# A change to a kernel

A Trainium2 kernel in Tile for eight cores. Each change is traced through the code before it is run; then its result is given, and at the end why.

## The inputs

From the reference program:

~~~python
kernel_name = 'mk_xattn_ffn_d1_seqx_r8_b92c80'
~~~

The reference program's inputs, by name, type and shape, before any split over the cores:

~~~text
x: bfloat16 [64, 64, 256]
ctx_2048: bfloat16 [64, 64, 256]
L0_xattn_Wq: bfloat16 [256, 256]
L0_xattn_Wk: bfloat16 [64, 256]
L0_xattn_Wv: bfloat16 [64, 256]
L0_xattn_Wfc: bfloat16 [256, 256]
L0_xattn_bfc: bfloat16 [256]
L0_ffn_gate_w: bfloat16 [8, 256]
L0_ffn_w1: bfloat16 [8, 256, 352]
L0_ffn_w2: bfloat16 [8, 176, 256]
L0_ffn_sw1: bfloat16 [176, 256]
L0_ffn_sw2: bfloat16 [176, 256]
L0_ffn_sw3: bfloat16 [256, 176]
~~~

## The kernel

This version passes the check below. Lines that stand in the diff are not repeated here, as marked.

~~~python
# ... lines 1 to 6 stand in the diff
F32 = mybir.dt.float32
BF16 = mybir.dt.bfloat16
U32 = mybir.dt.uint32
ALU = mybir.AluOpType
ACT = mybir.ActivationFunctionType
AX = mybir.AxisListType
ENG = mybir.EngineType
EPS = 1e-5
def input_shard_spec():
    sh = (("core_a", "core_b", "hbm"), None, None)
    return {"x": sh, "ctx_2048": sh}
def kernel(tc, ins, outs):
    nc = tc.nc
    out = outs[0]
    V, S, T, G = nc.vector, nc.scalar, nc.tensor, nc.gpsimd
    p = np.arange(128)
    f32c = np.zeros((128, 16), np.float32)
# ... lines 24 to 30 stand in the diff
        wp = es.enter_context(tc.tile_pool(name="wp", bufs=1))
        ap_ = es.enter_context(tc.tile_pool(name="ap", bufs=1))
        hp_ = es.enter_context(tc.tile_pool(name="hp", bufs=2))
        ps = es.enter_context(tc.tile_pool(name="ps", bufs=1, space=bass.MemoryType.PSUM))
        def bs(name, shape=(128, 512), dt=F32):
            return ps.tile(list(shape), dt, name=name, tag="s", bufs=6)
        def bm(name, shape=(128, 512), dt=F32):
            return ps.tile(list(shape), dt, name=name, tag="m", bufs=2)
        recv = [ap_.tile([128, 8, 256], BF16, name=f"recv{c}") for c in range(4)]
        xs = ap_.tile([128, 4, 256], BF16, name="xs")
        cs = ap_.tile([128, 4, 256], BF16, name="cs")
        ident = cp.tile([128, 128], BF16, name="ident")
        fc = cp.tile([128, 16], F32, name="fc")
        wq = wp.tile([128, 2, 256], BF16, name="wq")
        wkv = wp.tile([128, 256], BF16, name="wkv")
        wfc = wp.tile([128, 2, 256], BF16, name="wfc")
        bfc = cp.tile([128, 256], BF16, name="bfc")
        gw = wp.tile([8, 256], BF16, name="gw")
        swa = wp.tile([128, 2, 256], BF16, name="swa")
        swb = wp.tile([112, 256], BF16, name="swb")
        sw3 = wp.tile([128, 2, 176], BF16, name="sw3")
        w1 = wp.tile([128, 8, 2, 352], BF16, name="w1")
        w2 = wp.tile([128, 11, 256], BF16, name="w2")
        w1p = wp.tile([128, 2, 2, 11, 8, 16], BF16, name="w1p")
# ... lines 55 to 99 stand in the diff
            rs2 = ap_.tile([128, 4], F32, name="rs2")
            def stats(c0, c1, src, mv, rs):
                for c in range(c0, c1):
                    st = hp_.tile([128, 6], F32, name="st")
                    V.bn_stats(out=st[:], in_=src[:, c, :])
                    V.bn_aggr(out=mv[:, c, :], in_=st[:])
                ve = hp_.tile([128, c1 - c0], F32, name="ve")
                V.tensor_scalar_add(ve[:], mv[:, c0:c1, 1], EPS)
                G.tensor_tensor(out=rs[:, c0:c1], in0=ve[:], in1=nhalf[:, 0:c1 - c0], op=ALU.pow)
            def norm(c, src, dst, mv, rs):
                V.tensor_scalar(out=dst[:, c, :], in0=src[:, c, :], scalar1=mv[:, c, 0:1], scalar2=rs[:, c:c + 1],
                                op0=ALU.subtract, op1=ALU.mult)
            ctxT = ap_.tile([128, 2, 512], BF16, name="ctxT")
            kT = ap_.tile([128, 2, 512], BF16, name="kT")
            km = ap_.tile([128, 2, 8, 4, 64], BF16, name="km")
            xn = ap_.tile([128, 4, 256], BF16, name="xn")
            xnT = ap_.tile([128, 2, 512], BF16, name="xnT")
            xT = ap_.tile([128, 2, 512], BF16, name="xT")
            qT = ap_.tile([128, 2, 512], BF16, name="qT")
            wkT = wp.tile([128, 2, 8, 4, 8], BF16, name="wkT")
            wvT = wp.tile([128, 2, 64], BF16, name="wvT")
            wqT = wp.tile([128, 2, 256], BF16, name="wqT")
            def transp(pt, src, c0, c1):
                for c in range(c0, c1):
                    for k in range(2):
                        T.transpose(pt[:, k, (c - c0) * 128:(c - c0 + 1) * 128],
                                    src[:, c, k * 128:(k + 1) * 128], ident[:])
            def ctx_t(c0, c1):
                n = (c1 - c0) * 128
                pt = bs("pctx", (128, 2, n), BF16)
                transp(pt, cs, c0, c1)
                S.copy(ctxT[:, :, c0 * 128:c1 * 128], pt[:])
            def kproj(c0, c1):
                n = (c1 - c0) * 128
                sl = slice(c0 * 128, c1 * 128)
                pk = bs("pk", (128, 2, n))
                for t in range(2):
                    for k in range(2):
# ... lines 138 to 160 stand in the diff
                transp(pt, xn, c0, c1)
                V.tensor_copy(xnT[:, :, c0 * 128:c1 * 128], pt[:])
            def qproj(c0, c1):
                n = (c1 - c0) * 128
                sl = slice(c0 * 128, c1 * 128)
                pq = bs("pq", (128, 2, n))
                for t in range(2):
                    for k in range(2):
                        T.matmul(pq[:, t, :], lhsT=wqT[:, k, t * 128:(t + 1) * 128], rhs=xnT[:, k, sl],
                                 start=(k == 0), stop=(k == 1))
                S.copy(qT[:, :, sl], pq[:])
            def x_t(c0, c1, eng):
                n = (c1 - c0) * 128
                pt = bm("pxT", (128, 2, n), BF16)
                transp(pt, xs, c0, c1)
                eng(xT[:, :, c0 * 128:c1 * 128], pt[:])
            isq = 1.0 / float(np.sqrt(8.0))
            PT = ap_.tile([128, 4, 4, 2, 2, 2, 64], BF16, name="PT")
            rec = ap_.tile([128, 4, 32], F32, name="rec")
            x2 = ap_.tile([128, 4, 256], F32, name="x2")
            x2n = ap_.tile([128, 4, 256], BF16, name="x2n")
            x2nT = ap_.tile([128, 2, 512], BF16, name="x2nT")
            tl = ap_.tile([128, 4, 8], F32, name="tl")
            wfcT = wp.tile([128, 2, 256], BF16, name="wfcT")
            gT = wp.tile([128, 2, 8], BF16, name="gT")
            bfcT = wp.tile([128, 2, 128], BF16, name="bfcT")
            gwh = wp.tile([128, 2, 8], BF16, name="gwh")
            gwl = wp.tile([128, 2, 8], BF16, name="gwl")
            sgn = wp.tile([128, 8], F32, name="sgn")
            sc = {}
            def scores(units):
                for u in units:
                    sc[u] = bs("sc", (128, 2, 2, 2, 64))
                for t in range(2):
                    for jh in range(2):
                        for b in range(2):
                            for u in units:
                                c, r = divmod(u, 4)
                                tok = c * 128 + b * 64
                                T.matmul(sc[u][:, t, jh, b, :],
                                         lhsT=km[32 * r:32 * r + 32, t, 2 * c + b, 2 * jh:2 * jh + 2, :].rearrange("p j q -> p (j q)"),
                                         rhs=qT[32 * r:32 * r + 32, t, tok:tok + 64], start=True, stop=True)
            def exps(units):
                for u in units:
                    c, r = divmod(u, 4)
                    S.activation(PT[:, c, r].rearrange("p t jh b q -> p (t jh b q)"),
                                 sc[u][:].rearrange("p t jh b q -> p (t jh b q)"), ACT.Exp, scale=isq)
            st_ = {}
            def pvs(c):
                po = bm("po", (128, 8, 2, 2, 9))
                for g in range(8):
                    for jh in range(2):
                        for b in range(2):
                            T.matmul(po[64 * b:64 * b + 64, g, jh], lhsT=PT[:, c, g % 4, g // 4, jh, b, :],
                                     rhs=vbd[:, 2 * c + b, g], start=True, stop=True)
                pov = po[:].rearrange("p g jh jp e -> p (g jh jp) e")
                V.reciprocal(rec[:, c, :], pov[:, :, 8])
                ao = hp_.tile([128, 32, 8], BF16, name="ao")
# ... lines 219 to 249 stand in the diff
                eng(x2nT[:, :, c * 128:(c + 1) * 128], p2[:])
            mx = ap_.tile([128, 4, 8], F32, name="mx")
            ix = ap_.tile([128, 4, 8], U32, name="ix")
            dd = ap_.tile([128, 4, 8], F32, name="dd")
            th = ap_.tile([128, 4, 8], F32, name="th")
            ee = ap_.tile([128, 4, 8], F32, name="ee")
            zz = ap_.tile([128, 4], F32, name="zz")
            tt = ap_.tile([128, 4], F32, name="tt")
            ixf = ap_.tile([128, 4, 2], F32, name="ixf")
            oh = ap_.tile([128, 2, 4, 8], F32, name="oh")
            cw = ap_.tile([128, 4, 8], F32, name="cw")
            cwx = ap_.tile([128, 4, 8, 16], BF16, name="cwx")
            cwb = ap_.tile([128, 512], BF16, name="cwb")
            def router1(c0, c1):
                n = c1 - c0
                cl = slice(c0, c1)
                for c in range(c0, c1):
                    V.max(mx[:, c, :], tl[:, c, :])
                    V.max_index(ix[:, c, :], mx[:, c, :], tl[:, c, :])
                V.tensor_tensor(out=dd[:, cl], in0=mx[:, cl], in1=mx[:, cl, 0:1].broadcast_to([128, n, 8]),
                                op=ALU.subtract)
                V.tensor_tensor(out=dd[:, cl], in0=dd[:, cl], in1=rs2[:, cl].unsqueeze(2).broadcast_to([128, n, 8]),
                                op=ALU.mult)
                S.activation(th[:, cl], dd[:, cl], ACT.Tanh, scale=0.5)
                V.tensor_copy(ixf[:, cl], ix[:, cl, 0:2])
                for k in range(2):
                    V.tensor_tensor(out=oh[:, k, cl], in0=ixf[:, cl, k:k + 1].broadcast_to([128, n, 8]),
                                    in1=fc[:, 4:12].unsqueeze(1).broadcast_to([128, n, 8]), op=ALU.is_equal)
            def router2(c0, c1):
                n = c1 - c0
                cl = slice(c0, c1)
                V.tensor_scalar(out=ee[:, cl], in0=th[:, cl], scalar1=-1.0, scalar2=1.0, op0=ALU.mult, op1=ALU.add)
                V.reciprocal(ee[:, cl], ee[:, cl])
                V.scalar_tensor_tensor(out=ee[:, cl], in0=th[:, cl], scalar=1.0, in1=ee[:, cl],
                                       op0=ALU.add, op1=ALU.mult)
                V.tensor_reduce(zz[:, cl], ee[:, cl], axis=AX.X, op=ALU.add)
                V.tensor_tensor(out=tt[:, cl], in0=ee[:, cl, 0], in1=ee[:, cl, 1], op=ALU.add)
                V.scalar_tensor_tensor(out=tt[:, cl], in0=zz[:, cl], scalar=1e-20, in1=tt[:, cl],
                                       op0=ALU.mult, op1=ALU.add)
                V.reciprocal(tt[:, cl], tt[:, cl])
                for k in range(2):
                    V.tensor_tensor(out=oh[:, k, cl], in0=oh[:, k, cl], in1=ee[:, cl, k:k + 1].broadcast_to([128, n, 8]),
                                    op=ALU.mult)
                V.tensor_tensor(out=cw[:, cl], in0=oh[:, 0, cl], in1=oh[:, 1, cl], op=ALU.add)
                for c in range(c0, c1):
                    V.tensor_scalar_mul(cwx[:, c], cw[:, c].unsqueeze(2).broadcast_to([128, 8, 16]), tt[:, c:c + 1])
                pcw = bm("pcw", (128, n * 128), BF16)
# ... lines 297 to 307 stand in the diff
                        l = w1p[:, k, w, t].rearrange("p e i -> p (e i)")
                    else:
                        l = swaT[:, w, k, :]
                    T.matmul(dst, lhsT=l, rhs=x2nT[:, k, sl], start=(k == 0), stop=(k == 1))
            def up(ts, c0, c1, pool_mul):
                n = (c1 - c0) * 128
                nt = len(ts)
                sl = slice(c0 * 128, c1 * 128)
                gu = bs("gu", (128, 2, nt, n))
                if ts == [12]:
                    for k in range(2):
                        T.matmul(gu[0:112, 0, 0, :], lhsT=swbT[:, k, :], rhs=x2nT[:, k, sl], start=(k == 0), stop=(k == 1))
                    sg = hp_.tile([128, nt, n], BF16, name="sg", bufs=4)
                    S.activation(sg[0:48], gu[0:48, 0], ACT.Silu)
                    V.tensor_tensor(out=hT[0:48, 12, sl], in0=sg[0:48, 0], in1=gu[64:112, 0, 0], op=ALU.mult)
                    return
                for w in range(2):
                    for i, t in enumerate(ts):
                        up_mm(gu[:, w, i, :], t, w, sl)
                sg = hp_.tile([128, nt, n], BF16, name="sg", bufs=4)
                S.activation(sg[:], gu[:, 0], ACT.Silu)
# ... lines 329 to 337 stand in the diff
                sl = slice(c * 128, (c + 1) * 128)
                r = w2[:, t, :] if t < 11 else (sw3aT[:] if t == 11 else sw3bT[:])
                T.matmul(py[:, ci, :], lhsT=hT[:, t, sl], rhs=r, start=first, stop=last)
            ov = out.rearrange("(r c b) s d -> c (b s) r d", r=8, c=4)
            def send(py, ci, c):
                V.tensor_tensor(out=recv[c][:, 0, :], in0=py[:, ci, :], in1=x2[:, c, :], op=ALU.add)
                for arm in tc.SwitchCoreId([ENG.Pool, ENG.SP], n=256):
                    rank = arm.logical % 8
                    if rank == 0:
                        if c == 0:
                            cc.wait_entry_barrier(synchronizes=[r[:] for r in recv])
                        cc.wait_inc(cc.sems[c], inc_total(arm), acquire=[recv[c][:]])
                        nc.sync.dma_start(out=ov[c], in_=recv[c][:])
                    else:
                        dst = PhysicalAddress.from_phys(
                            logical_to_physical_core_id(arm.logical - rank, arm.node_id_4), node_id=arm.node_id_4)
                        cc.remote_dma(recv[c][:, rank, :], recv[c][:, 0, :], remote_sem=cc.sems[c],
                                      pid=dst.pnc, routing_id=dst.rid,
# ... lines 356 to 364 stand in the diff
            for k in range(2):
                T.transpose(pkv[:, k, :], wkv[:, k * 128:(k + 1) * 128], ident[:])
# ... lines 367 to 527 stand in the diff
    d = logical_to_physical_core_id(base, arm.node_id_4)
    n = 0
    for r in range(1, 8):
        s = logical_to_physical_core_id(base + r, arm.node_id_4)
        n += bin(get_dma_mask_from_physical(s, d)).count("1")
    return n
~~~

## The check

Each version is built for the chip and then run in the instruction-level simulator with its race detector on. The run must end, and the outputs must be finite and agree with the reference within bounds. A version can fail by a data race, a semaphore race, a deadlock, NaN or inf, wrong values, a read of memory that it has not written, or a refusal by the build. The simulator fills memory that was never written with NaN and refuses most reads of bytes that still belong to an earlier tile. Tile gives a tile its slot at its first write; tiles of one tag take their slots in the order in which the code first writes them, while other ready work may be reordered; a deadlock over slots is found when the kernel is built.

## Change 1, to the kernel above

~~~diff
--- before.py
+++ after.py
@@ -1,6 +1,5 @@
 import contextlib
 import numpy as np
-import ml_dtypes
 import concourse.bass as bass
 from concourse import mybir
 from concourse.libnrt import logical_to_physical_core_id, PhysicalAddress, get_dma_mask_from_physical
@@ -24,7 +23,6 @@
     for j in range(4):
         f32c[:, j] = ((p % 32) // 8 == j)
     f32c[:, 4:12] = np.arange(8)[None, :]
-    ident_d = nc.inline_tensor(np.eye(128, dtype=ml_dtypes.bfloat16), "ident_c")
     f32c_d = nc.inline_tensor(f32c, "f32_c")
     with contextlib.ExitStack() as es:
         cp = es.enter_context(tc.tile_pool(name="cp", bufs=1))
@@ -55,45 +53,51 @@
         xv = ins["x"].rearrange("(c b) s d -> (b s) c d", b=2)
         cv = ins["ctx_2048"].rearrange("(c b) s d -> (b s) c d", b=2)
         es.enter_context(tc.manual_schedule(engines={ENG.PE, ENG.Activation, ENG.DVE, ENG.Pool, ENG.SP}))
+        def w1_load(e):
+            nc.sync.dma_start(out=w1[:, e:e + 2].rearrange("p e k n -> p (e k) n"),
+                              in_=ins["L0_ffn_w1"][e:e + 2].rearrange("e (k p) n -> p (e k) n", p=128))
         nc.sync.dma_start(out=xs[:, 0, :], in_=xv[:, 0, :])
-        nc.scalar.dma_start(out=ident[:], in_=ident_d[:, :])
         nc.scalar.dma_start(out=cs[:, 0, :], in_=cv[:, 0, :])
-        nc.sync.dma_start(out=wkv[0:64, :], in_=ins["L0_xattn_Wk"][:, :])
-        nc.sync.dma_start(out=wkv[64:128, :], in_=ins["L0_xattn_Wv"][:, :])
-        nc.scalar.dma_start(out=wq[:], in_=ins["L0_xattn_Wq"].rearrange("(t p) i -> p t i", p=128))
+        S.preload_act_table(ACT.Exp)
         nc.sync.dma_start(out=xs[:, 1, :], in_=xv[:, 1, :])
+        nc.scalar.dma_start(out=wkv[0:64, :], in_=ins["L0_xattn_Wk"][:, :])
+        nc.scalar.dma_start(out=wkv[64:128, :], in_=ins["L0_xattn_Wv"][:, :])
+        nc.sync.dma_start(out=wq[:], in_=ins["L0_xattn_Wq"].rearrange("(t p) i -> p t i", p=128))
         nc.scalar.dma_start(out=cs[:, 1, :], in_=cv[:, 1, :])
         nc.sync.dma_start(out=xs[:, 2:4, :], in_=xv[:, 2:4, :])
         nc.sync.dma_start(out=cs[:, 2:4, :], in_=cv[:, 2:4, :])
         nc.sync.dma_start(out=wfc[:], in_=ins["L0_xattn_Wfc"].rearrange("(t p) i -> p t i", p=128))
-        S.preload_act_table(ACT.Exp)
-        nc.gpsimd.dma_start(out=fc[:], in_=f32c_d[:, :])
-        nc.gpsimd.dma_start(out=gw[:], in_=ins["L0_ffn_gate_w"][:, :])
-        nc.gpsimd.dma_start(out=bfc[:], in_=ins["L0_xattn_bfc"][:].unsqueeze(0).broadcast_to([128, 256]))
+        nc.sync.dma_start(out=bfc[:], in_=ins["L0_xattn_bfc"][:].unsqueeze(0).broadcast_to([128, 256]))
         for e in range(0, 8, 2):
-            nc.sync.dma_start(out=w1[:, e:e + 2].rearrange("p e k n -> p (e k) n"),
-                              in_=ins["L0_ffn_w1"][e:e + 2].rearrange("e (k p) n -> p (e k) n", p=128))
-        nc.sync.dma_start(out=w2[:].rearrange("p t h -> p (t h)"),
-                          in_=ins["L0_ffn_w2"].rearrange("e (i t) h -> (e i) (t h)", t=11))
+            w1_load(e)
+        nc.sync.dma_start(out=gw[:], in_=ins["L0_ffn_gate_w"][:, :])
+        for e in range(8):
+            nc.sync.dma_start(out=w2[16 * e:16 * e + 16], in_=ins["L0_ffn_w2"][e].rearrange("(t i) h -> i t h", i=16))
         nc.sync.dma_start(out=swa[:, 0, :], in_=ins["L0_ffn_sw1"][0:128, :])
         nc.sync.dma_start(out=swa[:, 1, :], in_=ins["L0_ffn_sw2"][0:128, :])
         nc.sync.dma_start(out=sw3[:], in_=ins["L0_ffn_sw3"].rearrange("(t p) i -> p t i", p=128))
         nhalf = cp.tile([128, 4], F32, name="nhalf")
         avg = cp.tile([128, 128], BF16, name="avg")
         nones = cp.tile([128, 128], BF16, name="nones")
+        vbd = ap_.tile([128, 8, 8, 2, 9], BF16, name="vbd")
+        hT = ap_.tile([128, 13, 512], BF16, name="hT")
+        sw3bT = wp.tile([128, 256], BF16, name="sw3bT")
         G.memset(nhalf[:], -0.5)
-        vbd = ap_.tile([128, 8, 8, 2, 9], BF16, name="vbd")
-        G.memset(vbd[:], 0.0)
+        G.memset(ident[:], 0.0)
+        G.affine_select(out=ident[:], in_=ident[:], pattern=[[-1, 128]], base=0, channel_multiplier=1,
+                        compare_op=ALU.not_equal, fill=1.0)
+        nc.gpsimd.dma_start(out=fc[:], in_=f32c_d[:, :])
+        V.memset(vbd[:], 0.0)
         for jp in range(2):
-            G.memset(vbd[64 * jp:64 * jp + 64, :, :, jp, 8:9], 1.0)
-        G.memset(avg[:], 1.0 / 128)
-        G.memset(nones[:], -1.0)
-        G.memset(swb[:], 0.0)
-        nc.gpsimd.dma_start(out=swb[0:48, :], in_=ins["L0_ffn_sw1"][128:176, :])
-        nc.gpsimd.dma_start(out=swb[64:112, :], in_=ins["L0_ffn_sw2"][128:176, :])
-        with tc.collective(
-            replica_groups=[list(range(8))], shared_outs=[r[:] for r in recv], sems=4
-        ) as cc:
+            V.memset(vbd[64 * jp:64 * jp + 64, :, :, jp, 8:9], 1.0)
+        V.memset(avg[:], 1.0 / 128)
+        V.memset(nones[:], -1.0)
+        V.memset(swb[:], 0.0)
+        V.memset(hT[:, 12, :], 0.0)
+        V.memset(sw3bT[:], 0.0)
+        nc.sync.dma_start(out=swb[0:48, :], in_=ins["L0_ffn_sw1"][128:176, :])
+        nc.sync.dma_start(out=swb[64:112, :], in_=ins["L0_ffn_sw2"][128:176, :])
+        if True:
             mv1 = ap_.tile([128, 4, 2], F32, name="mv1")
             mv2 = ap_.tile([128, 4, 2], F32, name="mv2")
             rs1 = ap_.tile([128, 4], F32, name="rs1")
@@ -138,23 +142,23 @@
                         T.matmul(pk[:, t, :], lhsT=wkT[:, k, 4 * t:4 * t + 4].rearrange("p a b c -> p (a b c)"),
                                  rhs=ctxT[:, k, sl], start=(k == 0), stop=(k == 1))
                 S.copy(kT[:, :, sl], pk[:])
+            def kmask(c0, c1):
+                sl = slice(c0 * 128, c1 * 128)
                 nb = 2 * (c1 - c0)
-                for t in range(2):
-                    for j in range(4):
-                        V.tensor_scalar_mul(km[:, t, 2 * c0:2 * c1, j, :],
-                                            kT[:, t, sl].rearrange("p (b q) -> p b q", b=nb), fc[:, j:j + 1])
+                for j in range(4):
+                    V.tensor_scalar_mul(km[:, :, 2 * c0:2 * c1, j, :],
+                                        kT[:, :, sl].rearrange("p t (b q) -> p t b q", b=nb), fc[:, j:j + 1])
             def vproj(c0, c1):
-                nb = 2 * (c1 - c0)
-                pv = bs("pv", (128, nb, 64))
-                for b in range(nb):
-                    tok = c0 * 128 + b * 64
+                pv = bs("pv", (128, c1 - c0, 64))
+                for c in range(c0, c1):
+                    for k in range(2):
+                        T.matmul(pv[:, c - c0, :], lhsT=ctxT[:, k, c * 128:(c + 1) * 128],
+                                 rhs=wvT[:, k, :], start=(k == 0), stop=(k == 1))
+                vv = vbd[:].rearrange("p (c b) g jp e -> p c b g jp e", b=2)
+                for b in range(2):
                     for jp in range(2):
-                        for k in range(2):
-                            T.matmul(pv[64 * jp:64 * jp + 64, b, :], lhsT=ctxT[:, k, tok:tok + 64],
-                                     rhs=wvT[:, k, :], start=(k == 0), stop=(k == 1))
-                for jp in range(2):
-                    V.tensor_copy(vbd[64 * jp:64 * jp + 64, 2 * c0:2 * c1, :, jp, 0:8],
-                                  pv[64 * jp:64 * jp + 64].rearrange("p b (g d) -> p b g d", g=8))
+                        V.tensor_copy(vv[64 * jp:64 * jp + 64, c0:c1, b, :, jp, 0:8],
+                                      pv[64 * b:64 * b + 64].rearrange("p c (g d) -> p c g d", g=8))
             def xn_t(c0, c1):
                 n = (c1 - c0) * 128
                 pt = bs("pxn", (128, 2, n), BF16)
@@ -219,31 +223,38 @@
                 V.tensor_tensor(out=ao[:], in0=pov[:, :, 0:8],
                                 in1=rec[:, c, :].unsqueeze(2).broadcast_to([128, 32, 8]), op=ALU.mult)
                 st_[c] = ao
-            def tail1(c, eng):
+            aTs = ap_.tile([128, 4, 2, 128], BF16, name="aTs")
+            def tail_a(c, eng):
                 ao = st_[c]
                 pa = bm("pa", (128, 2, 128), BF16)
                 for k in range(2):
                     T.transpose(pa[:, k, :], ao[:, 16 * k:16 * k + 16].rearrange("p a d -> p (a d)"), ident[:])
-                aT = hp_.tile([128, 2, 128], BF16, name="aT")
-                eng(aT[:], pa[:])
-                px = bm("px", (128, 264))
-                T.matmul(px[:, 0:256], lhsT=avg[:], rhs=bfc[:], start=True, stop=False)
-                for k in range(2):
-                    T.matmul(px[:, 0:256], lhsT=aT[:, k, :], rhs=wfcT[:, k, :], start=False, stop=(k == 1))
-                sl = slice(c * 128, (c + 1) * 128)
-                for k in range(2):
-                    T.matmul(px[:, 256:264], lhsT=xT[:, k, sl], rhs=gT[:, k, :], start=(k == 0), stop=False)
-                for k in range(2):
-                    T.matmul(px[:, 256:264], lhsT=bfcT[:, k, :], rhs=gT[:, k, :], start=False, stop=False)
-                for k in range(2):
-                    T.matmul(px[:, 256:264], lhsT=aT[:, k, :], rhs=gwl[:, k, :], start=False, stop=False)
-                for k in range(2):
-                    T.matmul(px[:, 256:264], lhsT=aT[:, k, :], rhs=gwh[:, k, :], start=False, stop=(k == 1))
-                V.tensor_tensor(out=x2[:, c, :], in0=px[:, 0:256], in1=xs[:, c, :], op=ALU.add)
+                eng(aTs[:, c], pa[:])
+            def tail_b(c):
+                px = bm("px", (128, 256))
+                T.matmul(px[:], lhsT=avg[:], rhs=bfc[:], start=True, stop=False)
+                for k in range(2):
+                    T.matmul(px[:], lhsT=aTs[:, c, k, :], rhs=wfcT[:, k, :], start=False, stop=(k == 1))
+                V.tensor_tensor(out=x2[:, c, :], in0=px[:], in1=xs[:, c, :], op=ALU.add)
                 stats(c, c + 1, x2, mv2, rs2)
-                V.scalar_tensor_tensor(out=tl[:, c, :], in0=sgn[:], scalar=mv2[:, c, 0:1], in1=px[:, 256:264],
-                                       op0=ALU.mult, op1=ALU.add)
+            def tail_c(c):
                 norm(c, x2, x2n, mv2, rs2)
+            def logits(c0, c1):
+                pl = bm("pl", (128, 2, 8))
+                for c in range(c0, c1):
+                    sl = slice(c * 128, (c + 1) * 128)
+                    o = pl[:, c - c0, :]
+                    for k in range(2):
+                        T.matmul(o, lhsT=xT[:, k, sl], rhs=gT[:, k, :], start=(k == 0), stop=False)
+                    for k in range(2):
+                        T.matmul(o, lhsT=bfcT[:, k, :], rhs=gT[:, k, :], start=False, stop=False)
+                    for k in range(2):
+                        T.matmul(o, lhsT=aTs[:, c, k, :], rhs=gwl[:, k, :], start=False, stop=False)
+                    for k in range(2):
+                        T.matmul(o, lhsT=aTs[:, c, k, :], rhs=gwh[:, k, :], start=False, stop=(k == 1))
+                for c in range(c0, c1):
+                    V.scalar_tensor_tensor(out=tl[:, c, :], in0=sgn[:], scalar=mv2[:, c, 0:1], in1=pl[:, c - c0, :],
+                                           op0=ALU.mult, op1=ALU.add)
             def tail2(c, eng):
                 p2 = bm("p2", (128, 2, 128), BF16)
                 transp(p2, x2n, c, c + 1)
@@ -297,11 +308,9 @@
                 for c in range(c0, c1):
                     T.transpose(pcw[:, (c - c0) * 128:(c - c0 + 1) * 128], cwx[:, c].rearrange("p e i -> p (e i)"), ident[:])
                 S.copy(cwb[:, c0 * 128:c1 * 128], pcw[:])
-            hT = ap_.tile([128, 13, 512], BF16, name="hT")
             swaT = wp.tile([128, 2, 2, 128], BF16, name="swaT")
             swbT = wp.tile([128, 2, 112], BF16, name="swbT")
             sw3aT = wp.tile([128, 256], BF16, name="sw3aT")
-            sw3bT = wp.tile([128, 256], BF16, name="sw3bT")
             def up_mm(dst, t, w, sl):
                 for k in range(2):
                     if t < 11:
@@ -329,9 +338,12 @@
                 if ts[0] >= 11:
                     V.tensor_tensor(out=hT[:, ts[0], sl].unsqueeze(1), in0=sg[:], in1=gu[:, 1], op=ALU.mult)
                     return
-                hu = hp_.tile([128, nt, n], BF16, name="hu", bufs=4)
+                hu = hp_.tile([128, nt, n], BF16, name="hu", bufs=6)
                 V.tensor_tensor(out=hu[:], in0=sg[:], in1=gu[:, 1], op=ALU.mult)
-                eng = G if pool_mul else V
+                if pool_mul is None:
+                    return lambda: mul(ts, sl, nt, n, hu, G)
+                mul(ts, sl, nt, n, hu, G if pool_mul else V)
+            def mul(ts, sl, nt, n, hu, eng):
                 eng.tensor_tensor(out=hT[:, ts[0]:ts[0] + nt, sl], in0=hu[:],
                                   in1=cwb[:, sl].unsqueeze(1).broadcast_to([128, nt, n]), op=ALU.mult)
             def down(py, ci, c, t, first, last):
@@ -356,9 +368,32 @@
                                       dma_engine_mask=get_dma_mask_from_physical(arm.pa.phys, dst.phys))
             def w1_perm(e, k):
                 G.tensor_copy(w1p[:, k, :, :, e, :],
-                              w1[:, e, k, :].rearrange("p (w i t) -> p w t i", w=2, t=11))
-            G.memset(hT[:, 12, :], 0.0)
-            G.memset(sw3bT[:], 0.0)
+                              w1[:, e, k, :].rearrange("p (w t i) -> p w t i", w=2, t=11))
+            def gate_weights():
+                pg = bm("pg", (128, 2, 8 + 128), BF16)
+                for k in range(2):
+                    T.transpose(pg[:, k, 0:8], gw[:, k * 128:(k + 1) * 128], ident[0:8, 0:8])
+                for k in range(2):
+                    T.transpose(pg[:, k, 8:136], bfc[:, k * 128:(k + 1) * 128], ident[:])
+                V.tensor_copy(gT[:], pg[:, :, 0:8])
+                V.tensor_copy(bfcT[:], pg[:, :, 8:136])
+            def gate_fold():
+                pgw = bm("pgw", (128, 3, 8))
+                for k in range(2):
+                    for o in range(2):
+                        T.matmul(pgw[:, k, :], lhsT=wfc[:, o, k * 128:(k + 1) * 128], rhs=gT[:, o, :],
+                                 start=(o == 0), stop=(o == 1))
+                for k in range(2):
+                    T.matmul(pgw[:, 2, :], lhsT=nones[:], rhs=gT[:, k, :], start=(k == 0), stop=(k == 1))
+                V.tensor_copy(gwh[:], pgw[:, 0:2, :])
+                V.tensor_copy(sgn[:], pgw[:, 2, :])
+                V.tensor_tensor(out=gwl[:], in0=pgw[:, 0:2, :], in1=gwh[:], op=ALU.subtract)
+            def wT4(dst, src, name, eng):
+                pt = bs(name, (128, 2, 256), BF16)
+                for o in range(2):
+                    for k in range(2):
+                        T.transpose(pt[:, k, o * 128:(o + 1) * 128], src[:, o, k * 128:(k + 1) * 128], ident[:])
+                eng(dst, pt[:])
             pkv = bm("pkv", (128, 2, 128), BF16)
             stats(0, 1, xs, mv1, rs1)
             ctx_t(0, 1)
@@ -367,161 +402,149 @@
             for k in range(2):
                 V.tensor_copy(wkT[:, k], pkv[:, k, 0:64].rearrange("p (g d) -> p g d", g=8)
                               .unsqueeze(2).broadcast_to([128, 8, 4, 8]))
+            stats(1, 2, xs, mv1, rs1)
+            wT4(wqT[:], wq, "pwq", S.copy)
+            kproj(0, 1)
             norm(0, xs, xn, mv1, rs1)
-            pwq = bm("pwq", (128, 2, 256), BF16)
-            for o in range(2):
-                for k in range(2):
-                    T.transpose(pwq[:, k, o * 128:(o + 1) * 128], wq[:, o, k * 128:(k + 1) * 128], ident[:])
-            S.copy(wqT[:], pwq[:])
             xn_t(0, 1)
-            kproj(0, 1)
             qproj(0, 1)
-            V.tensor_copy(wvT[:], pkv[:, :, 64:128])
-            scores([0, 1, 2, 3])
-            stats(1, 2, xs, mv1, rs1)
+            kmask(0, 1)
             ctx_t(1, 2)
             norm(1, xs, xn, mv1, rs1)
+            scores([0, 1, 2, 3])
             xn_t(1, 2)
             kproj(1, 2)
+            exps([0])
             qproj(1, 2)
-            exps([0, 1])
-            vproj(0, 1)
+            exps([1])
+            kmask(1, 2)
+            V.tensor_copy(wvT[:], pkv[:, :, 64:128])
             scores([4, 5])
-            exps([2, 3])
             stats(2, 4, xs, mv1, rs1)
             ctx_t(2, 4)
+            exps([2, 3])
+            vproj(0, 2)
+            wT4(wfcT[:], wfc, "pwf", S.copy)
             norm(2, xs, xn, mv1, rs1)
             norm(3, xs, xn, mv1, rs1)
-            w1_perm(0, 0)
-            w1_perm(0, 1)
-            pwf = bm("pwf", (128, 2, 256), BF16)
-            for o in range(2):
-                for k in range(2):
-                    T.transpose(pwf[:, k, o * 128:(o + 1) * 128], wfc[:, o, k * 128:(k + 1) * 128], ident[:])
-            V.tensor_copy(wfcT[:], pwf[:])
-            x_t(0, 2, V.tensor_copy)
-            pg = bm("pg", (128, 2, 8 + 128), BF16)
-            for k in range(2):
-                T.transpose(pg[:, k, 0:8], gw[:, k * 128:(k + 1) * 128], ident[0:8, 0:8])
-            for k in range(2):
-                T.transpose(pg[:, k, 8:136], bfc[:, k * 128:(k + 1) * 128], ident[:])
-            V.tensor_copy(gT[:], pg[:, :, 0:8])
-            V.tensor_copy(bfcT[:], pg[:, :, 8:136])
-            pgw = bm("pgw", (128, 3, 8))
-            for k in range(2):
-                for o in range(2):
-                    T.matmul(pgw[:, k, :], lhsT=wfc[:, o, k * 128:(k + 1) * 128], rhs=gT[:, o, :],
-                             start=(o == 0), stop=(o == 1))
-            for k in range(2):
-                T.matmul(pgw[:, 2, :], lhsT=nones[:], rhs=gT[:, k, :], start=(k == 0), stop=(k == 1))
-            V.tensor_copy(gwh[:], pgw[:, 0:2, :])
-            V.tensor_tensor(out=gwl[:], in0=pgw[:, 0:2, :], in1=gwh[:], op=ALU.subtract)
-            V.tensor_copy(sgn[:], pgw[:, 2, :])
             xn_t(2, 4)
+            kproj(2, 4)
             exps([4])
-            kproj(2, 4)
             qproj(2, 4)
             exps([5])
             pvs(0)
-            vproj(1, 2)
-            scores([6, 7, 8, 9])
+            kmask(2, 4)
+            scores([6, 7])
+            tail_a(0, V.tensor_copy)
             exps([6, 7])
-            tail1(0, V.tensor_copy)
+            scores([8, 9])
+            tail_b(0)
+            scores([10, 11])
+            exps([8])
             pvs(1)
-            for e in (0, 1):
-                for k in range(2):
-                    if e:
-                        w1_perm(e, k)
+            tail_c(0)
+            exps([9])
+            scores([12, 13])
+            tail_a(1, V.tensor_copy)
             vproj(2, 4)
-            exps([8, 9])
-            scores([10, 11, 12, 13])
-            tail1(1, V.tensor_copy)
-            for e in (2, 3):
+            tail2(0, V.tensor_copy)
+            exps([10, 11])
+            tail_b(1)
+            cc = es.enter_context(tc.collective(
+                replica_groups=[list(range(8))], shared_outs=[r[:] for r in recv], sems=4))
+            for e in range(8):
                 for k in range(2):
                     w1_perm(e, k)
-            tail2(0, S.copy)
-            exps([10, 11])
+            scores([14, 15])
+            gate_weights()
+            tail_c(1)
+            tail2(1, V.tensor_copy)
+            x_t(0, 2, V.tensor_copy)
+            exps([12, 13])
+            gate_fold()
+            exps([14, 15])
+            S.preload_act_table(ACT.Silu)
+            logits(0, 2)
+            router1(0, 2)
+            A = (0, 2)
+            m0 = up([0], *A, None)
+            m1 = up([1], *A, None)
+            router2(0, 2)
+            m0()
+            m1()
             pvs(2)
-            router1(0, 2)
-            scores([14, 15])
-            tail2(1, S.copy)
-            exps([12, 13, 14, 15])
-            S.preload_act_table(ACT.Silu)
-            router2(0, 2)
-            for e in (4, 5, 6, 7):
-                for k in range(2):
-                    w1_perm(e, k)
-            A = (0, 2)
-            up([0], *A, True)
-            x_t(2, 4, S.copy)
-            up([1], *A, True)
+            up([2], *A, True)
+            up([3], *A, True)
+            tail_a(2, S.copy)
+            up([4], *A, True)
             pvs(3)
-            up([2], *A, True)
-            tail1(2, S.copy)
-            up([3], *A, True)
-            up([4], *A, True)
+            tail_b(2)
+            up([5], *A, True)
+            up([6], *A, True)
+            tail_c(2)
+            tail_a(3, S.copy)
+            up([7], *A, True)
+            tail_b(3)
             tail2(2, S.copy)
-            up([5], *A, True)
-            tail1(3, S.copy)
+            up([8], *A, True)
             pw1 = bm("pw1", (128, 512), BF16)
             for w in range(2):
                 for k in range(2):
                     T.transpose(pw1[:, w * 256 + k * 128:w * 256 + k * 128 + 128], swa[:, w, k * 128:(k + 1) * 128], ident[:])
             S.copy(swaT[:].rearrange("p w k o -> p (w k o)"), pw1[:])
-            up([6], *A, True)
+            tail_c(3)
+            up([9], *A, True)
             tail2(3, S.copy)
             pw2 = bm("pw2", (128, 2, 112), BF16)
             for k in range(2):
                 T.transpose(pw2[:, k, :], swb[:, k * 128:(k + 1) * 128], ident[0:112, 0:112])
             S.copy(swbT[:], pw2[:])
-            up([7], *A, True)
-            router1(2, 4)
+            up([10], *A, False)
+            x_t(2, 4, S.copy)
             pw3 = bm("pw3", (128, 2, 256), BF16)
             for t in range(2):
                 T.transpose(pw3[:, 0, t * 128:(t + 1) * 128], sw3[:, t, 0:128], ident[:])
                 T.transpose(pw3[0:48, 1, t * 128:(t + 1) * 128], sw3[:, t, 128:176], ident[:])
             S.copy(sw3aT[:], pw3[:, 0, :])
             S.copy(sw3bT[0:48], pw3[0:48, 1, :])
-            up([8], *A, True)
-            router2(2, 4)
-            up([9], *A, False)
-            up([10], *A, False)
             up([11], *A, False)
+            logits(2, 4)
             up([12], *A, False)
+            router1(2, 4)
             pyA = bm("pyA", (128, 2, 256))
             order = list(range(13))
             B = (2, 3)
             C = (3, 4)
-            pairs = [[0, 1], [2, 3], [4, 5], [6, 7], [8, 9], [10], [11], [12]]
+            pairs = [[11], [12], [0, 1], [2, 3], [4, 5], [6, 7], [8, 9], [10]]
             dn = [(ci, t) for ci in range(2) for t in order]
-            di = 0
-            for i, pr in enumerate(pairs):
-                up(pr, *B, i in (0, 2))
-                for _ in range(4):
-                    if di < len(dn):
-                        ci, t = dn[di]
+            def down_a(n):
+                for _ in range(n):
+                    if di[0] < len(dn):
+                        ci, t = dn[di[0]]
                         down(pyA, ci, ci, t, t == 0, t == 12)
                         if t == 12:
                             send(pyA, ci, ci)
-                        di += 1
-            while di < len(dn):
-                ci, t = dn[di]
-                down(pyA, ci, ci, t, t == 0, t == 12)
-                if t == 12:
-                    send(pyA, ci, ci)
-                di += 1
+                        di[0] += 1
+            di = [0]
+            for i, pr in enumerate(pairs):
+                if i == 2:
+                    router2(2, 4)
+                up(pr, *B, i in (2, 4))
+                down_a(4)
+            down_a(26)
             pyB = bm("pyB", (128, 1, 256))
-            dn = order[:]
+            od = [11, 12] + list(range(11))
+            dn2 = od[:]
             for i, pr in enumerate(pairs):
-                up(pr, *C, i in (0, 2))
+                up(pr, *C, i in (2, 4))
                 for _ in range(2):
-                    if dn:
-                        t = dn.pop(0)
-                        down(pyB, 0, 2, t, t == 0, t == 12)
+                    if dn2:
+                        t = dn2.pop(0)
+                        down(pyB, 0, 2, t, t == od[0], t == od[-1])
             send(pyB, 0, 2)
             pyC = bm("pyC", (128, 1, 256))
-            for t in order:
-                down(pyC, 0, 3, t, t == 0, t == 12)
+            for t in od:
+                down(pyC, 0, 3, t, t == od[0], t == od[-1])
             send(pyC, 0, 3)
 def inc_total(arm):
     base = arm.logical - arm.logical % 8
~~~

### Trace

1. The diff, in order.
 - Import of `ml_dtypes` and `ident_d` go; `ident` is now built on Pool.
 - The loads change queue and order; `w2` is loaded per expert with a new row split; `swb`, `vbd`, `avg`, `nones`, `hT[:, 12]` and `sw3bT` are cleared on Vector.
 - `with tc.collective` becomes `if True:`, and `cc` is entered later through `es`.
 - `kproj` splits off `kmask`; `vproj` puts 128 tokens on partitions.
 - `tail1` becomes `tail_a`, `tail_b`, `tail_c`, `logits`, with a new `aTs`.
 - `up` may return a deferred `mul`; tag `hu` goes from 4 to 6.
 - `w1_perm` changes its split; `gate_weights`, `gate_fold` and `wT4` are factored out, with `pwq` and `pwf` moved from tag m to s.
 - The main sequence, `pairs` and the down order are rearranged.

2. Identity. `G.memset(ident[:], 0.0)` is followed by `affine_select` in place with value p - j. Where `not_equal` holds the zero stays; at p = j, `fill=1.0` lands. The result is eye(128). Does a Pool core read another core's partitions here? Each element reads its own partition, so the Trainium skill's warning (GPSIMD Engine Reference) that consecutive Pool instructions do not order the cores against each other does not bite. `ident_d` and `ml_dtypes` have no remaining use.

3. Expert layout. `w1` has 352 = 2 * 11 * 16 columns. The new `"p (w t i) -> p w t i"` puts column w*176 + t*16 + i into `w1p[:, k, w, t, e, i]`. `up_mm` takes `(e i)` as 128 columns, so `hT[16e+i, t]` is hidden unit t*16+i of expert e. `w2[16e+i, t, h]` comes from `"(t i) h -> i t h", i=16`, row t*16+i. First: e=0, t=0, i=0, row 0; middle: t=5, i=3, row 83; last: t=10, i=15, row 175. Both sides agree, whereas either alone would have given wrong values. `cwx` holds 16 copies per e, still matching. The destination slice is [16, 11, 256], the same as the source.

4. `vproj`. Each `pv[:, c - c0, :]` is 128 tokens by 64, two matmuls with start at k=0, groups one after another in one bank. `pvs` needs `vbd[64*jp+q, 2c+b, g, jp, d]` = v[c*128+64b+q, 8g+d]. The copy writes `vv[64*jp.., c0:c1, b, :, jp, 0:8]` from `pv[64*b..]`, with token 64b+q on partition 64b+q: right for all four (b, jp). Does an input at 64 with an output at 0 break a Vector rule? There is one tensor input, from PSUM; the skill page on VectorE treats differing start quadrants as a hang only for two SBUF inputs. Shapes are [64, n, 8, 8] on both sides. `V.memset(vbd[:], 0.0)` and the 1.0 columns precede on Vector, and Tile tracks the overlaps.

5. `kmask`. `km[:, :, 2c0:2c1, j, :]` is [128, 2, nb, 64]; the `kT` view is the same shape; `fc` starts at partition 0, as does the input. Calls: (0,1) before `scores([0..3])`, (1,2) before `scores([4, 5])`, (2,4) before `scores([8, 9])`. Each unit's c is covered.

6. Does tag s (6 banks) ever overrun, a new first write preceding the release of all six? After `scores([0, 1, 2, 3])` four are live; `pxn` and `pk` take the other two briefly; `exps([0])` precedes `pq`; `exps([1])` precedes `scores([4, 5])`. Then sc2..sc5 are live with `pctx` a fifth. A strict ring would put sc5 on sc2's slot, but the old order put `pk` six tiles after sc0, before `exps([0, 1])`, and Tile allocates from a free pool. Middle: 8..11 are live, at most four; 10..13 plus `pv` make five. Last: 12..15 make four. Each `gu` is read inside its own `up`; at 2*1*256 or 2*2*128 fp32 it is exactly 2 KiB, one bank.

7. Tag m (2). `pkv` is held until `V.tensor_copy(wvT[:], pkv[:, :, 64:128])`; no other bm tile comes before that copy, since `pwq` is now on s. Then `po`, `pa`, `px`, `p2`, `pg`, `pgw`, `pl` and `pcw` are each consumed in their own function. `pyA` is held across the B loop while `pcw` of `router2(2, 4)` takes the other slot. `pyB` and `pyC` come after `pyA`'s last send or beside it. No cycle.

8. Accumulation. Did splitting `px` disturb a group? `px` holds one group: avg, then two k. In `pl`, c=c0 runs eight matmuls to stop before c0+1 starts, and a later `first_mm` clears only bits, not data. `pgw` likewise runs its groups in turn. `pyA` finishes ci=0 at t=12 before ci=1 starts.

9. SBUF rings in `hp_`. `ao` (2): `tail_a(0)` comes before `pvs(2)`, `tail_a(1)` too, `tail_a(2)` before `pvs(3)`. `hu` (6): `m0` and `m1` leave two pending until after `router2(0, 2)`; each later `hu` has its `mul` in the same call. Growth is 2 KiB for `aTs` and 1 KiB for `hu`, small.

10. Writers before reads. `logits(0, 2)` needs `xT` (x_t(0, 2)), `gT` and `bfcT` (`gate_weights`), `gwh`, `gwl`, `sgn` (`gate_fold`), `aTs` and `mv2` for 0 and 1 (`tail_a`, `tail_b`): all earlier. `up([0], *A, None)` needs `x2nT` 0..255 from `tail2(0)` and `tail2(1)`, and `w1p` from sixteen `w1_perm` calls: earlier. `m0` reads `cwb` and is issued after `router2(0, 2)`. `logits(2, 4)` follows `x_t(2, 4)` and `tail_b(3)`; `router1(2, 4)` follows. `mul` is defined before `m0()` runs; `di` is set before `down_a`.

11. Down loops. `pairs` starts [11], [12], which need no `cwb`; `router2(2, 4)` comes at i=2 before [0, 1]. `down_a(4)` in eight trips offers 32 for 26 entries, all on chunks 0 and 1, whose `hT` rows were finished in the A phase. First: t=0..3; i=3 reaches t=12 and sends chunk 0; i=6 sends chunk 1; the final call does nothing. For C, 8*2 covers 13 with chunk 2; start is at 11 and stop at 10, matching `od`. `hT[:, 12]` rows 48..127 and `sw3bT` rows 48..127 are zeroed on Vector.

12. Collective. `send` closes over `cc`, assigned before the first `send`. `es` unwinds in reverse, so the collective closes before the schedule and the pools. Pool meets the entry ahead of `w1_perm`; rank 0 still calls `wait_entry_barrier` at c == 0. Could rank 0's Pool, waiting in `wait_inc` before its `mul` for [4, 5], block a peer? Peers only send there and wait for no later work of rank 0. `inc_total` and the masks are untouched. What the entry emits is not printed.

13. Tables. All `exps` precede the Silu preload; Tanh after Silu already occurred in the old `router1(2, 4)`.

14. Weighing. No fault was met. The riskiest new access is the half-crossing copy into `vbd`, closed by `pv[64 * b:64 * b + 64]` paired with index b of `vv`; next is the late collective entry, closed by its position before every `send`. The forecast is that the version passes, with residual doubt over the collective entered in mid-kernel.

Verdict before the run: it passes the check (chance of passing: 84 in 100).

### Result

The version passed the check.

## Why change 1 passed

A near version read memory that it had not written, or went out of bounds:

~~~text
concourse.bass_interp.WorkerFailure: Worker process crashed during simulation: 1 (exit code 1), 2 (exit code 1), 3 (exit code 1), 4 (exit code 1), 5 (exit code 1), 6 (exit code 1), 7 (exit code 1), 8 (exit code 1)
Worker 1 raised RuntimeError: Attempt to read data for sbuf tensor cwb_218 (id: 69) accessed memory that's uninitialized
(The other workers' errors are in this exception's `raised`, and on stderr.)
~~~

From that version to this one:

~~~diff
--- before.py
+++ after.py
@@ -339,7 +339,10 @@
                     V.tensor_tensor(out=hT[:, ts[0], sl].unsqueeze(1), in0=sg[:], in1=gu[:, 1], op=ALU.mult)
                     return
-                hu = hp_.tile([128, nt, n], BF16, name="hu", bufs=4)
+                hu = hp_.tile([128, nt, n], BF16, name="hu", bufs=6)
                 V.tensor_tensor(out=hu[:], in0=sg[:], in1=gu[:, 1], op=ALU.mult)
-                eng = G if pool_mul else V
+                if pool_mul is None:
+                    return lambda: mul(ts, sl, nt, n, hu, G)
+                mul(ts, sl, nt, n, hu, G if pool_mul else V)
+            def mul(ts, sl, nt, n, hu, eng):
                 eng.tensor_tensor(out=hT[:, ts[0]:ts[0] + nt, sl], in0=hu[:],
                                   in1=cwb[:, sl].unsqueeze(1).broadcast_to([128, nt, n]), op=ALU.mult)
@@ -465,7 +468,9 @@
             router1(0, 2)
             A = (0, 2)
-            up([0], *A, True)
+            m0 = up([0], *A, None)
+            m1 = up([1], *A, None)
             router2(0, 2)
-            up([1], *A, True)
+            m0()
+            m1()
             pvs(2)
             up([2], *A, True)
@@ -513,19 +518,17 @@
             pairs = [[11], [12], [0, 1], [2, 3], [4, 5], [6, 7], [8, 9], [10]]
             dn = [(ci, t) for ci in range(2) for t in order]
-            di = 0
             def down_a(n):
-                nonlocal_di[0] += 0
                 for _ in range(n):
-                    if nonlocal_di[0] < len(dn):
-                        ci, t = dn[nonlocal_di[0]]
+                    if di[0] < len(dn):
+                        ci, t = dn[di[0]]
                         down(pyA, ci, ci, t, t == 0, t == 12)
                         if t == 12:
                             send(pyA, ci, ci)
-                        nonlocal_di[0] += 1
-            nonlocal_di = [0]
+                        di[0] += 1
+            di = [0]
             for i, pr in enumerate(pairs):
+                if i == 2:
+                    router2(2, 4)
                 up(pr, *B, i in (2, 4))
-                if i == 0:
-                    router2(2, 4)
                 down_a(4)
             down_a(26)
~~~

The version holds because every read of `cwb` is issued after the write that fills its columns. The riskiest place is the A phase: `up([0], *A, None)` and `up([1], *A, None)` come ahead of `router2(0, 2)`, whose last line `S.copy(cwb[:, c0 * 128:c1 * 128], pcw[:])` is the only printed writer of columns 0..255. With `None`, `up` stops after `hu` and returns `lambda: mul(ts, sl, nt, n, hu, G)`. `m0()` and `m1()` run after `router2`, so the Pool multiply finds its data.

The near version called `up([0], *A, True)` before `router2(0, 2)`. Its Pool `tensor_tensor` read `cwb[:, sl]` with no earlier write. Dependencies come from accesses already traced, so a later write cannot order that read. The message names `cwb_218` as uninitialized. It does not name the instruction, but this is the only printed read of `cwb` placed before its writer. The deciding rule, that memory read must have been written, comes from the check and the message. The other differing lines do not bear: `router2(2, 4)` precedes `up([0, 1], *B, ...)` in both versions, and renaming `nonlocal_di` changes nothing. The version before the change was safe since `router2(0, 2)` stood before `up([0], *A, True)`. What the near version would compute on a chip was not run.

The trace in hindsight. Step 10 decided it: "`m0` reads `cwb` and is issued after `router2(0, 2)`". Step 14 ranked other places higher than this one.

Step 12 is false in "rank 0's Pool, waiting in `wait_inc`": by default that call executes nothing and holds no engine; later reads and writes of `recv[c]` on that core wait for the count. Its conclusion of no blockage stands.

Step 6 is false in "exactly 2 KiB" for every `gu`: singles over B or C, such as `[10]`, take 2*1*128 fp32, which is 1 KiB. They still fit one bank.

Step 1 is inexact in "cleared on Vector" for `avg` and `nones`: the memsets fill them with 1/128 and -1.0. Nothing turned on it.

Step 12 also rests on the unprinted entry of the collective, and step 6 on free-pool allocation. The pass settles both doubts for the simulator.

To carry over. When work is moved ahead of the routine that fills a buffer, find each read of that buffer and check that it is issued after the write to those same columns. Where a call returns a deferred function, check where that function is run.
